# Main loop: the first state term of each chunk's scan output moves from the vector engine to the scalar engine, with a new handoff semaphore

A Trainium2 kernel in raw Bass, reviewed for correctness before it was run.

## The reference

~~~python
import numpy as np
import jax
import jax.numpy as jnp
def _softmax(x, axis=-1):
    return jax.nn.softmax(x, axis=axis)
def _gelu(x):
    return jax.nn.gelu(x, approximate=True)
def _silu(x):
    return jax.nn.silu(x)
def _sigmoid(x):
    return jax.nn.sigmoid(x)
def _layernorm(x, axis=-1, eps=1e-05):
    m = jnp.mean(x, axis=axis, keepdims=True)
    v = jnp.var(x, axis=axis, keepdims=True)
    return (x - m) / jnp.sqrt(v + eps)
def _scatter_add(tgt, idx, src, axis=0):
    return tgt.at[idx].add(src)
def _segment_sum(src, seg, n):
    return jax.ops.segment_sum(src, seg, n)
kernel_name = 'mk_recurrent_d1_jaxref_r4_f62941'
def setup_inputs(seed: int=0):
    np.random.seed(seed)
    _w = jnp.asarray
    def _L0_attn_setup():
        import jax, jax.numpy as jnp
        import numpy as np
        import math
        D_INNER, D_STATE, D_CONV, DT_RANK = (512, 16, 4, 128)
        B_SZ, T_LEN = (1, 512)
        def _ssm_forward(x, conv_w, conv_b, xproj_w, dtproj_w, dtproj_b, A_log, D_param):
            B, T, D = x.shape
            N = A_log.shape[1]
            k = conv_w.shape[-1]
            xc = jax.lax.conv_general_dilated(x.transpose(0, 2, 1), conv_w, window_strides=(1,), padding=[(k - 1, 0)], feature_group_count=D, dimension_numbers=('NCH', 'OIH', 'NCH'))
            xc = xc + conv_b[None, :, None]
            x_conv = jax.nn.silu(xc).transpose(0, 2, 1)
            proj = jnp.einsum('btd,pd->btp', x_conv, xproj_w)
            dt_in = proj[..., :DT_RANK]
            B_in = proj[..., DT_RANK:DT_RANK + N]
            C_in = proj[..., DT_RANK + N:]
            delta = jax.nn.softplus(jnp.einsum('btr,dr->btd', dt_in, dtproj_w) + dtproj_b)
            A = -jnp.exp(A_log)
            a = jnp.exp(delta[..., None] * A[None, None])
            b = delta[..., None] * B_in[:, :, None, :] * x_conv[..., None]
            def step(h, ab):
                a_t, b_t = ab
                h = a_t * h + b_t
                return (h, h)
            _, hs = jax.lax.scan(step, jnp.zeros((B, D, N), x.dtype), (a.transpose(1, 0, 2, 3), b.transpose(1, 0, 2, 3)))
            h_all = hs.transpose(1, 0, 2, 3)
            y = jnp.einsum('btdn,btn->btd', h_all, C_in) + x * D_param
            return y
        key = jax.random.key(seed)
        ks = jax.random.split(key, 8)
        x = jax.random.normal(ks[0], (B_SZ, T_LEN, D_INNER), jnp.float32)
        conv_w = jax.random.normal(ks[1], (D_INNER, 1, D_CONV), jnp.float32) * 0.3
        conv_b = jax.random.normal(ks[2], (D_INNER,), jnp.float32) * 0.1
        xproj_w = jax.random.normal(ks[3], (DT_RANK + 2 * D_STATE, D_INNER), jnp.float32) * (1.0 / math.sqrt(D_INNER))
        dtproj_w = jax.random.normal(ks[4], (D_INNER, DT_RANK), jnp.float32) * (1.0 / math.sqrt(DT_RANK))
        dt = jnp.exp(jax.random.uniform(ks[5], (D_INNER,)) * (math.log(0.1) - math.log(0.001)) + math.log(0.001))
        dtproj_b = dt + jnp.log(-jnp.expm1(-dt))
        A_log = jnp.broadcast_to(jnp.log(jnp.arange(1, D_STATE + 1, dtype=jnp.float32))[None, :], (D_INNER, D_STATE))
        D_param = jnp.ones((D_INNER,), jnp.float32)
        return {'x': x, 'conv_w': conv_w, 'conv_b': conv_b, 'xproj_w': xproj_w, 'dtproj_w': dtproj_w, 'dtproj_b': dtproj_b, 'A_log': A_log, 'D_param': D_param}
    _L0_attn_in = _L0_attn_setup()
    def _L0_ffn_setup():
        import jax, jax.numpy as jnp
        import numpy as np
        D_MODEL = 512
        HIDDEN = 4 * D_MODEL
        N_EXPERTS = 8
        TOP_K = 2
        CAP_FACTOR = 1.0
        key = jax.random.key(seed)
        ks = jax.random.split(key, 6)
        x = jax.random.normal(ks[0], (4, 512, D_MODEL), dtype=jnp.float32)
        wg = jax.random.normal(ks[1], (D_MODEL, N_EXPERTS), dtype=jnp.float32) * (1.0 / np.sqrt(D_MODEL))
        fc1_w = jax.random.normal(ks[2], (N_EXPERTS, D_MODEL, HIDDEN), dtype=jnp.float32) * 0.02
        fc1_b = jnp.zeros((N_EXPERTS, HIDDEN), dtype=jnp.float32)
        fc2_w = jax.random.normal(ks[3], (N_EXPERTS, HIDDEN, D_MODEL), dtype=jnp.float32) * 0.02
        fc2_b = jnp.zeros((N_EXPERTS, D_MODEL), dtype=jnp.float32)
        return {'x': x, 'wg': wg, 'fc1_w': fc1_w, 'fc1_b': fc1_b, 'fc2_w': fc2_w, 'fc2_b': fc2_b}
    _L0_ffn_in = _L0_ffn_setup()
    _d = {'L0_attn_x': _L0_attn_in['x'], 'L0_attn_conv_w': _L0_attn_in['conv_w'], 'L0_attn_conv_b': _L0_attn_in['conv_b'], 'L0_attn_xproj_w': _L0_attn_in['xproj_w'], 'L0_attn_dtproj_w': _L0_attn_in['dtproj_w'], 'L0_attn_dtproj_b': _L0_attn_in['dtproj_b'], 'L0_attn_A_log': _L0_attn_in['A_log'], 'L0_attn_D_param': _L0_attn_in['D_param'], 'L0_ffn_wg': _L0_ffn_in['wg'], 'L0_ffn_fc1_w': _L0_ffn_in['fc1_w'], 'L0_ffn_fc1_b': _L0_ffn_in['fc1_b'], 'L0_ffn_fc2_w': _L0_ffn_in['fc2_w'], 'L0_ffn_fc2_b': _L0_ffn_in['fc2_b']}
    _x0 = _d['L0_attn_x']
    _d['L0_attn_x'] = jax.random.normal(jax.random.fold_in(jax.random.key(seed), 1), (2, 2048, 512), dtype=_x0.dtype)
    del _x0
    return _d
def reference(L0_attn_x, L0_attn_conv_w, L0_attn_conv_b, L0_attn_xproj_w, L0_attn_dtproj_w, L0_attn_dtproj_b, L0_attn_A_log, L0_attn_D_param, L0_ffn_wg, L0_ffn_fc1_w, L0_ffn_fc1_b, L0_ffn_fc2_w, L0_ffn_fc2_b):
    def _L0_attn_ref(x, conv_w, conv_b, xproj_w, dtproj_w, dtproj_b, A_log, D_param):
        import jax, jax.numpy as jnp
        import numpy as np
        import math
        D_INNER, D_STATE, D_CONV, DT_RANK = (512, 16, 4, 128)
        B_SZ, T_LEN = (1, 512)
        def _ssm_forward(x, conv_w, conv_b, xproj_w, dtproj_w, dtproj_b, A_log, D_param):
            B, T, D = x.shape
            N = A_log.shape[1]
            k = conv_w.shape[-1]
            xc = jax.lax.conv_general_dilated(x.transpose(0, 2, 1), conv_w, window_strides=(1,), padding=[(k - 1, 0)], feature_group_count=D, dimension_numbers=('NCH', 'OIH', 'NCH'))
            xc = xc + conv_b[None, :, None]
            x_conv = jax.nn.silu(xc).transpose(0, 2, 1)
            proj = jnp.einsum('btd,pd->btp', x_conv, xproj_w)
            dt_in = proj[..., :DT_RANK]
            B_in = proj[..., DT_RANK:DT_RANK + N]
            C_in = proj[..., DT_RANK + N:]
            delta = jax.nn.softplus(jnp.einsum('btr,dr->btd', dt_in, dtproj_w) + dtproj_b)
            A = -jnp.exp(A_log)
            a = jnp.exp(delta[..., None] * A[None, None])
            b = delta[..., None] * B_in[:, :, None, :] * x_conv[..., None]
            def step(h, ab):
                a_t, b_t = ab
                h = a_t * h + b_t
                return (h, h)
            _, hs = jax.lax.scan(step, jnp.zeros((B, D, N), x.dtype), (a.transpose(1, 0, 2, 3), b.transpose(1, 0, 2, 3)))
            h_all = hs.transpose(1, 0, 2, 3)
            y = jnp.einsum('btdn,btn->btd', h_all, C_in) + x * D_param
            return y
        return _ssm_forward(x, conv_w, conv_b, xproj_w, dtproj_w, dtproj_b, A_log, D_param)
    def _L0_ffn_ref(x, wg, fc1_w, fc1_b, fc2_w, fc2_b):
        import jax, jax.numpy as jnp
        import numpy as np
        D_MODEL = 512
        HIDDEN = 4 * D_MODEL
        N_EXPERTS = 8
        TOP_K = 2
        CAP_FACTOR = 1.0
        B, L, D = x.shape
        S = B * L
        E = wg.shape[1]
        K = TOP_K
        C = int(K * S * CAP_FACTOR) // E
        xt = x.reshape(S, D)
        scores = jax.nn.softmax(xt.astype(jnp.float32) @ wg.astype(jnp.float32), axis=-1)
        gate_vals, idx = jax.lax.top_k(scores, K)
        gate_vals = gate_vals / jnp.clip(jnp.sum(gate_vals, axis=-1, keepdims=True), 1e-09)
        counts = jnp.zeros((E,), jnp.int32)
        disp = jnp.zeros((E, C, D), x.dtype)
        pos_safe_l, valid_l = ([], [])
        for s in range(K):
            mask = jax.nn.one_hot(idx[:, s], E, dtype=jnp.int32)
            loc = jnp.cumsum(mask, axis=0) - 1 + counts[None, :]
            pos = jnp.sum(loc * mask, axis=-1)
            counts = counts + jnp.sum(mask, axis=0)
            valid = pos < C
            pos_safe = jnp.where(valid, pos, 0)
            disp = disp.at[idx[:, s], pos_safe].add(xt * valid[:, None].astype(x.dtype))
            pos_safe_l.append(pos_safe)
            valid_l.append(valid)
        h = jax.nn.gelu(jnp.einsum('ecd,edh->ech', disp, fc1_w) + fc1_b[:, None, :], approximate=False)
        eo = jnp.einsum('ech,ehd->ecd', h, fc2_w) + fc2_b[:, None, :]
        y = jnp.zeros((S, D), x.dtype)
        for s in range(K):
            g = (gate_vals[:, s] * valid_l[s].astype(gate_vals.dtype)).astype(x.dtype)
            y = y + g[:, None] * eo[idx[:, s], pos_safe_l[s]]
        return y.reshape(B, L, D)
    x = L0_attn_x
    xn = _layernorm(x, axis=-1)
    s = _L0_attn_ref(xn, L0_attn_conv_w, L0_attn_conv_b, L0_attn_xproj_w, L0_attn_dtproj_w, L0_attn_dtproj_b, L0_attn_A_log, L0_attn_D_param)
    g = _silu(_L0_ffn_ref(xn, L0_ffn_wg, L0_ffn_fc1_w, L0_ffn_fc1_b, L0_ffn_fc2_w, L0_ffn_fc2_b))
    x = x + s * g
    return x
_drawn_inputs = setup_inputs
def setup_inputs(seed=0):
    import zlib
    import numpy as np
    out = dict(_drawn_inputs(seed))
    spreads = {'L0_attn_D_param': (1.0, 0.2), 'L0_ffn_fc1_b': (0.0, 0.1), 'L0_ffn_fc2_b': (0.0, 0.1)}
    factors = {}
    for name, (base, spread) in spreads.items():
        noise = np.random.default_rng([zlib.crc32(name.encode()), seed]).standard_normal(out[name].shape)
        drawn = base * np.exp(spread * noise) if base else spread * noise
        out[name] = jnp.asarray(drawn.astype(out[name].dtype))
    for name, factor in factors.items():
        out[name] = (out[name] * factor).astype(out[name].dtype)
    return out
~~~

## The kernel before

This version passed the check below.

Parts that the change does not touch are left out, as marked.

~~~python
from contextlib import ExitStack
import numpy as np
import concourse.bass as bass
from concourse import mybir
F32 = mybir.dt.float32
F32R = mybir.dt.float32r
I32 = mybir.dt.int32
ALU = mybir.AluOpType
ACT = mybir.ActivationFunctionType
AX = mybir.AxisListType.X
ds = bass.ds
P = 128
B, T, D = 2, 2048, 512
S = B * T
KT = D // P
N = 16
TAPS = 4
R = 128
E, HID = 8, 2048
CAP = 2 * S // E
CH = 512
NCH = S // CH
CPB = T // CH
TPC = CH // P
NT = S // P
TILES = CAP // P
QH = 512
NQ = HID // QH
HT = QH // P
HALO = TAPS - 1
EPS = 1e-5
TRASH = E * CAP
NPQ = N // NQ
C_TAP, C_CONVB, C_DTB, C_ALOG = 0, TAPS, TAPS + 1, TAPS + 2
class Scratch:
    def __init__(self, nc):
        def dram(name, shape):
            return nc.dram_tensor(name, shape, F32).ap()
# ... lines 39 to 45 left out
def memory(nc, ctx):
    def sb(name, shape, dt=F32):
        return ctx.enter_context(nc.sbuf_tensor(name, shape, dt))
    def psum(name, shape):
        return ctx.enter_context(nc.psum_tensor(name, shape, F32))
    def sems(prefix, names):
        return {n: ctx.enter_context(nc.semaphore(prefix + n)) for n in names.split()}
# ... lines 53 to 55 left out
def front(nc, a, dr, keep):
    with ExitStack() as ctx:
# ... lines 58 to 106 left out
        HALVES = (slice(0, KT // 2), slice(KT // 2, KT))
        FIRST_SCATTERS, NEXT_SCATTERS = 24, 7
        AHEAD = 2
# ... lines 110 to 115 left out
        def _(sp):
# ... lines 117 to 133 left out
            for u in range(2):
                store(NCH - 2 + u, u)
            sp.wait_ge(s_["cleared"], 1)
            sp.wait_ge(s_["consts"], 16 * len(consts))
            sp.dma_start(dr.slots[0:TRASH].rearrange("(e p j) k -> p e j k", p=P, j=TILES), vacant[:]).then_inc(s_["defaults"], 16)
# ... lines 139 to 163 left out
        def _(pe):
# ... lines 165 to 226 left out
            def turn_c(ch):
                pe.wait_ge(s_["bc_rows"], ch + 2)
                apart(pe, s_["pe_at"])
                for tb in range(TPC):
                    mm = pe.transpose(pX[:, 1, tb * 2 * N:(tb + 1) * 2 * N], bcrows[:, tb * P:(tb + 1) * P], ident[0:2 * N, 0:2 * N])
                mm.then_inc(s_["ct"], 1)
            pe.wait_ge(s_["placed"], 1)
            pe.wait_ge(s_["diag"], 1)
# ... lines 235 to 245 left out
        def _(act):
# ... lines 247 to 249 left out
            def copy_xT(ch):
                for kt in range(KT):
                    act.wait_ge(s_["xT"], KT * ch + KT + kt + 2)
                    act.activation(xnT[:, ds(ch, 1), kt, HALO:], pT[:, kt, :].unsqueeze(1), ACT.Copy)
                    act.activation(xnT[:, ds(ch + 1, 1), kt, 0:HALO], pT[:, kt, CH - HALO:].unsqueeze(1), ACT.Copy).then_inc(s_["xT_copied"], 1)
            def copy_lgT(ch):
                act.wait_ge(s_["lgT"], ch + 1)
                act.wait_ge(s_["lg"], ch + 1)
                act.activation(lgT[:], pX[0:E, 0, :], ACT.Copy).then_inc(s_["lgT_copied"], 1)
            def copy_lg(ch):
                act.wait_ge(s_["lg"], ch + 2)
                act.activation(logits[:, ds(TPC * ch, TPC), :], pX[:, 1, 0:TPC * E].rearrange("p (j e) -> p j e", e=E), ACT.Copy).then_inc(s_["lg_copied"], 1)
            copy_xT(0)
            with act.Fori(0, NCH - 1) as ch:
# ... lines 264 to 268 left out
            act.wait_ge(s_["consts"], 16 * len(consts))
            act.wait_ge(s_["cleared"], 1)
            act.wait_ge(s_["shifted"], 1)
            act.activation(rt[1][:], rt[0][:], ACT.Exp).then_inc(s_["exped"], 1)
# ... lines 273 to 283 left out
            def copy_projection(ch):
                act.wait_ge(s_["proj"], ch + 2)
                act.wait_ge(s_["dt"], KT * ch + 1)
                act.activation(dtin[:], pX[:, 0, :], ACT.Copy).then_inc(s_["dtin"], 1)
                act.wait_ge(s_["b_out"], 16 * ch + 16)
                act.activation(bcrows[:], pX[0:2 * N, 1, :], ACT.Copy).then_inc(s_["bc_rows"], 1)
            def copy_ct(ch):
                act.wait_ge(s_["ct"], ch + 1)
                apart(act, s_["act_at"])
                act.activation(keep["ct"][:, ds(TPC * ch, TPC), :], pX[:, 1, 0:TPC * 2 * N].rearrange("p (j n) -> p j n", n=2 * N)[:, :, N:], ACT.Copy).then_inc(s_["ct_copied"], 1)
            def softplus(ch):
                act.wait_ge(s_["soft"], 2 * ch + 2)
                for h in HALVES:
# ... lines 297 to 301 left out
                    act.wait_ge(s_["absz"], 2 * ch + h.stop // 2)
                    act.activation(za[:, h], za[:, h], ACT.Exp, scale=-1.0).then_inc(s_["expz"], 1)
                act.wait_ge(s_["expz"], 2 * ch + 2)
                act.wait_ge(s_["delta_out"], 16 * ch + 16)
# ... lines 306 to 325 left out
        def _(pool):
# ... lines 327 to 338 left out
            for ch in range(NCH):
                end = min(len(choices), FIRST_SCATTERS + ch * NEXT_SCATTERS)
                for s, t in choices[begin:end]:
                    pool.indirect_dma_start(dr.slots, bass.IndirectOffsetOnAxis(ap=place[:, s, t:t + 1], axis=0),
                                            entry[:, s, t, :], None).then_inc(s_["scattered"], 16)
                begin = end
                pool.wait_ge(s_["rounded"], 2 * ch + 1)
# ... lines 346 to 354 left out
                for n, h in enumerate(HALVES):
                    pool.wait_ge(s_["delta"], 2 * ch + n + 2)
                    pool.tensor_tensor(u_now[:, h], ln[:, h], xnT[:, ch, h, HALO:], ALU.mult).then_inc(s_["u_done"], 1)
            pool.wait_ge(s_["first_rows"], 16 * TPC)
        @block.vector
        def _(dve):
            dve.sem_inc(s_["normed"], 2)
            dve.sem_inc(s_["soft"], 2)
            dve.sem_inc(s_["delta"], 1)
            dve.memset(zeros[:], 0.0).then_inc(s_["cleared"], 1)
            def measure(ch, u, i):
                dve.wait_ge(s_[f"x_in{u}"], 16 * i + 16)
# ... lines 367 to 373 left out
                dve.wait_ge(s_["stats"], (TPC + 2) * ch + TPC + 1)
                dve.tensor_scalar(moments[:, u, :, 1], moments[:, u, :, 1], EPS, None, ALU.add).then_inc(s_["stats"], 1)
                dve.wait_ge(s_["stats"], (TPC + 2) * ch + TPC + 2)
                dve.sem_inc(s_["moments"], 1)
# ... lines 378 to 446 left out
            for s in range(2):
# ... lines 448 to 457 left out
                link(dve.tensor_tensor(c1[:], c1[:], c0[:], ALU.add))
                link(dve.tensor_scalar(c2[:], c0[:], float(CAP), None, ALU.is_le))
                link(dve.tensor_tensor(c1[:], c1[:], tokens[:, 1 + s, :], ALU.subtract))
                link(dve.tensor_tensor(c1[:], c1[:], c2[:], ALU.mult))
                link(dve.tensor_tensor(c1[:], c1[:], tokens[:, 1 + s, :], ALU.add))
                link(dve.tensor_copy(place[:, s, :], c1[:]))
            dve.sem_inc(s_["placed"], 1)
            dve.wait_ge(s_["neg_a"], 1)
            link(dve.tensor_scalar(keep["neg_a"][:], keep["neg_a"][:], -1.0, None, ALU.mult))
            def soft(ch):
                for n, h in enumerate(HALVES):
                    dve.wait_ge(s_["expz"], 2 * ch + n + 1)
                    dve.wait_ge(s_["delta"], 2 * ch + 1)
                    dve.tensor_scalar(back[:, h], za[:, h], 1.0, -1.0, ALU.add, ALU.add).then_inc(s_["rounded"], 1)
                h = HALVES[1]
                dve.wait_ge(s_["rounded"], 2 * ch + 2)
                dve.tensor_tensor(back[:, h], za[:, h], back[:, h], ALU.subtract).then_inc(s_["dropped_dve"], 1)
                for h in HALVES[::-1]:
                    dve.wait_ge(s_["dropped" if h.start == 0 else "dropped_dve"], ch + 1)
                    dve.scalar_tensor_tensor(out=back[:, h], in0=z[:, h], scalar=0.0, in1=back[:, h], op0=ALU.max, op1=ALU.add).then_inc(s_["soft"], 1)
                dve.wait_ge(s_["soft"], 2 * ch + 4)
                for n, h in enumerate(HALVES):
                    dve.wait_ge(s_["lnz"], 2 * ch + n + 1)
                    dve.tensor_tensor(ln[:, h], ln[:, h], back[:, h], ALU.add).then_inc(s_["delta"], 1)
            for ch in range(1, AHEAD):
                convolve(ch)
# ... lines 484 to 491 left out
            dve.tensor_copy(keep["gate"][:], filled[:, :, :, 1])
            dve.tensor_scalar(keep["row"][:, E], vacant[:, 0, :, 0], float(S - 1), None, ALU.min)
            dve.tensor_scalar(keep["row"][:, 0:E], filled[:, :, :, 0], float(S - 1), None, ALU.min).then_inc(s_["indexed"], 1)
            soft(NCH - 1)
            dve.wait_ge(s_["indexed"], 1)
def main_loop(nc, a, dr, keep):
    with ExitStack() as ctx:
        sb, psum, sems = memory(nc, ctx)
        ident = sb("m_ident", [P, P])
        raw, got = keep["raw"], keep["got"]
        w1h, w1l = sb("w1h", [P, KT, QH], F32R), sb("w1l", [P, KT, QH], F32R)
        w2h, w2l = sb("w2h", [P, HT, D], F32R), sb("w2l", [P, HT, D], F32R)
        xTh, xTl = sb("xTh", [P, KT, CAP], F32R), sb("xTl", [P, KT, CAP], F32R)
        hh, hl = sb("hh", [P, 2, HT, 512], F32R), sb("hl", [P, 2, HT, 512], F32R)
        part = sb("part", [P, TILES, D])
        b2 = sb("b2_sb", [P, D])
        row_now = sb("row_now", [P, TILES], I32)
        add_now = sb("add_now", [P, TILES], I32)
        u, delta = sb("u_sb", [P, KT, CH]), sb("delta_sb", [P, KT, CH])
        s_acc = sb("s_acc", [P, TPC, D])
        abuf = sb("a_sb", [P, NPQ, KT, CH])
        ub = sb("ub_sb", [P, 2, 2, CH])
        brow = sb("brow_sb", [P, 2, CH])
        state = sb("state", [P, N * KT])
        warm = sb("warm", [P, 2])
        pm = psum("pm", [P, 4, 512])
        pt = psum("pt", [P, 4, 512])
        s_ = sems("m_", """ident raw_in w_hi w_lo x_got0 x_got1 x_got2 x_got3 x_turned x_hi x_lo l1 gelu h_free l2
            acc_free exp h_turned summed bmul scan b_in0 b_in1 d_in u_in0 u_in1 s_out0 s_out1 s_out2 s_out3
            b2_in staged add_staged added0 added1 cleared biased carried act_at dve_at pool_at sp_at""")
        block = ctx.enter_context(nc.Block())
        STEPS = 16
        LAG = 4
        GROUPS = STEPS * NQ
        LATE = 6
        def groups(e, q, s):
            return GROUPS * e + STEPS * q + s - LAG
        def bank(s, last):
            return s % 4 if not last or s < 8 else 2 * (s - 8) % 4
        def chunks(eng, body):
            body(0)
            with eng.Fori(1, NCH - 1) as e:
                body(e)
            body(NCH - 1)
        def begins(e):
            return isinstance(e, int) and e == 0
        def ends(e):
            return isinstance(e, int) and e == NCH - 1
        def quarters(e, eng, quarter):
            quarter(e * NQ, 0, True, False)
            with eng.Fori(1, NQ - 1) as q:
                quarter(e * NQ + q, q, False, False)
            quarter(e * NQ + NQ - 1, NQ - 1, False, not ends(e))
        @block.sync
        def _(sp):
            sp.sem_inc(s_["raw_in"], 16)
            sp.dma_start(ident[:], a["ident"]).then_inc(s_["ident"], 16)
            def chunk(e):
# ... lines 550 to 553 left out
                def weights(it, which):
                    sp.wait_ge(s_["w_lo"], 2 * it + which + 1)
                    sp.wait_ge(s_["w_hi"], 2 * it + which + 1)
                    src = a["w1" if which == 0 else "w2"][ds(it, 1)].rearrange("o p f -> p (o f)")
                    sp.dma_start(raw[:], src).then_inc(s_["raw_in"], 16)
                def load_u(h):
                    sp.wait_ge(s_["bmul"], 8 * NQ * e + 3 + h)
                    sp.dma_start(u[:, 2 * h:2 * h + 2], dr.u[ds(e, 1), :, 2 * h:2 * h + 2, :].rearrange("o p k t -> p (o k) t")).then_inc(s_[f"u_in{h}"], 16)
                def store_s(tb):
                    sp.wait_ge(s_["summed"], GROUPS * e - LAG + 5 + tb)
                    apart(sp, s_["sp_at"])
                    sp.dma_start(dr.s[ds((e - 1) * CH + tb * P, P)], s_acc[:, tb, :]).then_inc(s_[f"s_out{tb}"], 16)
                def quarter(it, q, first, last):
                    if not (first and begins(e)):
                        weights(it, 0)
                    if first:
# ... lines 570 to 573 left out
                    if first:
                        load_u(1)
                        sp.wait_ge(s_["biased"], TILES * e + 1)
                        sp.dma_start(b2[:], a["fc2_b"][ds(e, 1)].to_broadcast([P, D])).then_inc(s_["b2_in"], 16)
                    weights(it, 1)
                    load_b(it, q, 1)
                    if first and not begins(e):
                        for tb in range(TPC):
                            store_s(tb)
                    for m in range(2, NPQ):
                        load_b(it, q, m)
                quarters(e, sp, quarter)
            chunks(sp, chunk)
            for tb in range(TPC):
                sp.wait_ge(s_["summed"], GROUPS * NCH - LAG + 5 + tb)
                sp.dma_start(dr.s[(NCH - 1) * CH + tb * P:(NCH - 1) * CH + (tb + 1) * P], s_acc[:, tb, :]).then_inc(s_[f"s_out{tb}"], 16)
            for tb in range(TPC):
                sp.wait_ge(s_[f"s_out{tb}"], 16 * NCH + 16)
        @block.tensor
        def _(pe):
# ... lines 594 to 607 left out
            def turn_h(e, q, s, first, last):
                m, tb = (s - LAG) // 4 % NPQ, (s - LAG) % 4
                g = groups(e, q, s)
                if tb == 0:
                    pe.wait_ge(s_["scan"], 8 * (e * NQ + q) + 2 * ((s - LAG) // 4) + 4)
                if first and s < 4:
                    if s % 2 == 0:
                        pe.wait_ge(s_["summed"], groups(e, q, -2 + s // 2) + 5)
                    else:
                        pe.wait_ge(s_["x_lo"], TILES * e + 6 + s // 2 + 3)
                elif last and s >= 8:
                    pe.wait_ge(s_["summed"], groups(e, q, 4 + 2 * (s - 8) if s < 10 else s - 2) + 5)
                else:
                    pe.wait_ge(s_["summed"], g + 1)
                for kt in range(KT):
                    mm = pe.transpose(pt[:, bank(s, last), kt * P:(kt + 1) * P], abuf[:, m, kt, tb * P:(tb + 1) * P], ident[:])
                mm.then_inc(s_["h_turned"], 1)
            for t in range(TPC):
                turn_x(0, t, pm[:, t, :])
            def chunk(e):
                def quarter(it, q, first, last):
                    def step(s):
                        if not (first and begins(e) and s < LAG):
                            turn_h(e, q, s, first, last)
                    pe.wait_ge(s_["w_lo"], 2 * it + 2)
                    for s in range(8):
                        g, j = s // 4, s % 4
                        if first and j == 0:
                            pe.wait_ge(s_["x_lo"], TILES * e + 4 * g + 6)
                        if s < 4:
                            pe.wait_ge(s_["acc_free"], 8 * it + s + 5)
                        else:
                            pe.wait_ge(s_["h_free"], 8 * it + s - 3)
                        for kt in range(KT):
# ... lines 642 to 644 left out
                        mm.then_inc(s_["l1"], 1)
                        if first and begins(e) and s < 2:
                            for t in (TPC + 2 * s, TPC + 2 * s + 1):
                                turn_x(0, t, pt[:, t - TPC, :])
                        step(s)
                    pe.wait_ge(s_["w_lo"], 2 * it + 3)
                    for t in range(TILES):
                        g, c = t // 4, (t % 4) * P
                        if t < 4:
                            pe.wait_ge(s_["h_free"], 8 * it + 5 + t)
                        else:
                            pe.wait_ge(s_["acc_free"], 8 * it + t - 4 + 9)
                        for j in range(HT):
# ... lines 658 to 660 left out
                        step(8 + t)
                        if last:
                            if t < 2:
                                pe.wait_ge(s_["summed"], groups(e, q, 5 + 2 * t) + 5)
                            else:
                                pe.wait_ge(s_["x_lo"], TILES * (e + 1) + t - 2 + 3)
                            turn_x(e + 1, t, pt[:, (1 + 2 * t) % 4, :])
                quarters(e, pe, quarter)
            chunks(pe, chunk)
            for s in range(LAG):
                turn_h(NCH, 0, s, False, False)
        @block.scalar
        def _(act):
            act.sem_inc(s_["w_hi"], 1)
            act.sem_inc(s_["exp"], 1)
            act.wait_ge(s_["cleared"], 1)
            def split_x(e, t, bank):
                act.wait_ge(s_["x_turned"], TILES * e + t + 5)
                act.activation(xTh[:, :, t * P:(t + 1) * P], bank.rearrange("p (k s) -> p k s", k=KT), ACT.Copy).then_inc(s_["x_hi"], 1)
            def split_w(it, which):
                hi = w1h if which == 0 else w2h
                act.wait_ge(s_["raw_in"], 16 * (2 * it + which) + 16)
                act.wait_ge(s_["l1" if which == 0 else "l2"], 8 * it + 1)
                act.activation(hi[:].rearrange("p k f -> p (k f)"), raw[:], ACT.Copy).then_inc(s_["w_hi"], 1)
            def going(e):
                return keep["going"][:, ds(e, 1)]
            def chunk(e):
                def bias_part(t):
                    if t % 4 == 0:
                        act.wait_ge(s_[f"added{t // 4}"], 64 * e + 64)
                        act.wait_ge(s_["b2_in"], 16 * e + 16)
                        apart(act, s_["act_at"])
                    gate = keep["gate"][:].rearrange("p e j -> p (e j)")[:, ds(TILES * e + t, 1)]
                    act.activation(part[:, t, :], b2[:], ACT.Copy, scale=gate).then_inc(s_["biased"], 1)
                def quarter(it, q, first, last):
                    def exp(i):
                        m, h = i // 2, i % 2
                        if h == 0 and not (first and begins(e)):
                            act.wait_ge(s_["h_turned"], 16 * it + 4 * m - 12)
                            apart(act, s_["act_at"])
                            ends = abuf[:, m, :, CH - 1:CH]
                            if first:
                                act.activation(state[:, (N - NPQ + m) * KT:(N - NPQ + m + 1) * KT].unsqueeze(2), ends, ACT.Copy,
                                               scale=going(e)).then_inc(s_["carried"], 1)
                            else:
                                act.activation(state[:, ds(q * NPQ * KT + (m - NPQ) * KT, KT)].unsqueeze(2), ends, ACT.Copy,
                                               scale=going(e + 1)).then_inc(s_["carried"], 1)
                            act.wait_ge(s_["h_turned"], 16 * it + 4 * m - 12)
                            act.wait_ge(s_["carried"], 4 * it + m - 3)
                        for k in range(2):
                            kt = 2 * h + k
                            col = (q * NPQ + m) * KT + kt
                            op = act.activation(abuf[:, m, kt, :], delta[:, kt, :], ACT.Exp,
                                                scale=keep["neg_a"][:].rearrange("p n k -> p (n k)")[:, ds(col, 1)])
                        op.then_inc(s_["exp"], 1)
                    if not (first and begins(e)):
                        split_w(it, 0)
                    tokens = first and not begins(e)
                    lag = 2 if tokens else 0
                    for i in range(LATE + lag):
                        if tokens:
                            split_x(e, i, pt[:, (1 + 2 * i) % 4, :])
                        if first and i == lag:
                            act.wait_ge(s_["d_in"], 16 * e + 16)
                        if i >= lag:
                            exp(i - lag)
                        if first and begins(e) and i == 1:
                            for t in range(TPC, TILES):
                                split_x(0, t, pt[:, t - TPC, :])
                    act.activation(warm[:, 1:2], warm[:, 0:1], ACT.Gelu)
                    for g in range(2):
                        for j in range(HT):
                            act.wait_ge(s_["l1"], 8 * it + 4 * g + j + 2)
                            apart(act, s_["act_at"])
                            bias = keep["b1"][:, ds(4 * it + j, 1)]
                            act.activation(hh[:, g, j, :], pm[:, j, :], ACT.Gelu, bias=bias)
                            act.activation(pm[:, j, :], pm[:, j, :], ACT.Gelu, bias=bias).then_inc(s_["gelu"], 1)
                            if g == 0 and j == 1:
                                split_w(it, 1)
                        if g == 0:
                            for i in range(LATE, 8):
                                exp(i)
                    if first:
                        for t in range(TILES):
                            bias_part(t)
                quarters(e, act, quarter)
            split_w(0, 0)
            for t in range(TPC):
                split_x(0, t, pm[:, t, :])
            chunks(act, chunk)
        @block.gpsimd
        def _(pool):
            pool.sem_inc(s_["w_lo"], 1)
            pool.sem_inc(s_["bmul"], 4)
            def stage_rows(e):
                pool.wait_ge(s_["x_turned"], TILES * e + 4)
                pool.tensor_copy(row_now[:], keep["row"][:, ds(e, 1), :].rearrange("p o j -> p (o j)")).then_inc(s_["staged"], 1)
            def gather(e, t):
                pool.wait_ge(s_["staged"], e + 1)
                pool.wait_ge(s_["x_turned"], TILES * e + t + 1)
                apart(pool, s_["pool_at"])
                pool.indirect_dma_start(got[:, t % 4, :], None, dr.xn, bass.IndirectOffsetOnAxis(ap=row_now[:, t:t + 1], axis=0)).then_inc(s_[f"x_got{t % 4}"], 16)
            def stage_adds(e):
                pool.wait_ge(s_["acc_free"], 8 * NQ * e + 8)
                pool.tensor_copy(add_now[:], keep["add_row"][:, ds(e, 1), :].rearrange("p o j -> p (o j)")).then_inc(s_["add_staged"], 1)
                pool.wait_ge(s_["add_staged"], e + 1)
                apart(pool, s_["pool_at"])
            def add_tile(t):
                pool.indirect_dma_start(dr.y, bass.IndirectOffsetOnAxis(ap=add_now[:, t:t + 1], axis=0), part[:, t, :], None,
                                        compute_op=ALU.add).then_inc(s_[f"added{t // 4}"], 16)
            LOWS = {0: (0, 1), 2: (1, 0), 3: (1, 1)}
            ADDS = {1: (0, 1), 2: (2, 3), 3: (4,), 4: (5, 6), 5: (7,)}
            GATHERS = {1: (0, 1), 2: (2,), 3: (3,), 5: (4, 5), 6: (6,), 7: (7,)}
            stage_rows(0)
            def chunk(e):
                def quarter(it, q, first, last):
# ... lines 777 to 784 left out
                    low(0, 0)
                    if first and begins(e):
                        gather(0, TPC)
                        low(0, 1)
                        for t in range(TPC + 1, TILES):
                            gather(0, t)
                    for i in range(8):
                        m, h = i // 2, i % 2
                        if first and i < 2:
                            pool.wait_ge(s_[f"u_in{i}"], 16 * e + 16)
                        if h == 0:
                            pool.wait_ge(s_[f"b_in{m % 2}"], 16 * (2 * it + m // 2) + 16)
                        pool.wait_ge(s_["scan"], 8 * it + i + 1)
                        pool.tensor_tensor(ub[:, h], u[:, 2 * h:2 * h + 2, :], brow[:, m % 2:m % 2 + 1, :].to_broadcast([P, 2, CH]), ALU.mult).then_inc(s_["bmul"], 1)
                        if i in LOWS and not (first and begins(e) and i == 0):
                            low(*LOWS[i])
                        if first:
                            if i == 1:
                                if begins(e):
                                    pool.wait_ge(s_["cleared"], 3)
                                stage_adds(e)
                            for t in ADDS.get(i, ()):
# ... lines 807 to 810 left out
                            for t in GATHERS.get(i, ()):
                                gather(e + 1, t)
                quarters(e, pool, quarter)
            chunks(pool, chunk)
            pool.tensor_copy(add_now[:], keep["add_row"][:, NCH, :]).then_inc(s_["add_staged"], 1)
            pool.wait_ge(s_["add_staged"], NCH + 1)
            for t in range(TILES):
                pool.wait_ge(s_["acc_free"], 8 * NQ * NCH + t + 1)
                add_tile(t)
            for g in range(2):
                pool.wait_ge(s_[f"added{g}"], 64 * (NCH + 1))
        @block.vector
        def _(dve):
            dve.memset(warm[:], 0.0).then_inc(s_["cleared"], 1)
            dve.memset(state[:], 0.0).then_inc(s_["cleared"], 1)
            dve.wait_ge(s_["cleared"], 2)
            for name, credits in (("x_lo", 2), ("acc_free", 8), ("scan", 2), ("summed", 4), ("biased", 1),
                                  ("s_out0", 16), ("s_out1", 16), ("s_out2", 16), ("s_out3", 16)):
                dve.sem_inc(s_[name], credits)
            def low_x(e, t, bank):
                dve.wait_ge(s_["x_hi"], TILES * e + t + 1)
                dve.tensor_tensor(xTl[:, :, t * P:(t + 1) * P], bank.rearrange("p (k s) -> p k s", k=KT),
                                  xTh[:, :, t * P:(t + 1) * P].bitcast(F32), ALU.subtract).then_inc(s_["x_lo"], 1)
            def sum_up(e, q, s, first, last):
                n, tb, g = (s - LAG) // 4, (s - LAG) % 4, groups(e, q, s)
                dve.wait_ge(s_["h_turned"], g + 1)
                dve.wait_ge(s_["summed"], g + 1)
                starts = first and n == 0
                behind = first and n < 0
                c = keep["ct"][:].rearrange("p t n -> p (t n)")
                if behind:
                    c = c[:, ds((TPC * (e - 1) + tb) * N + N + n, 1)]
                else:
                    c = c[:, ds((TPC * e + tb) * N + q * NPQ + n, 1)]
                h, acc = pt[:, bank(s, last), :], s_acc[:, tb, :]
                if starts:
                    dve.wait_ge(s_[f"s_out{tb}"], 16 * e + 16)
                    dve.tensor_scalar(acc, h, c, None, ALU.mult).then_inc(s_["summed"], 1)
                else:
                    dve.scalar_tensor_tensor(out=acc, in0=h, scalar=c, in1=acc, op0=ALU.mult, op1=ALU.add).then_inc(s_["summed"], 1)
            for t in range(TPC):
                low_x(0, t, pm[:, t, :])
            dve.memset(part[:], 0.0).then_inc(s_["cleared"], 1)
            dve.wait_ge(s_["cleared"], 3)
            def chunk(e):
                def low_h(it, s):
                    g, j = s // 4, s % 4
                    dve.wait_ge(s_["gelu"], 8 * it + s + 1)
                    dve.tensor_tensor(hl[:, g, j, :], pm[:, j, :], hh[:, g, j, :].bitcast(F32), ALU.subtract).then_inc(s_["h_free"], 1)
                def add_part(it, t, first):
                    gate = keep["gate"][:].rearrange("p e j -> p (e j)")[:, ds(8 * e + t, 1)]
                    if first:
                        dve.wait_ge(s_["biased"], TILES * e + t + 2)
                    dve.wait_ge(s_["l2"], 8 * it + t + 2)
                    dve.scalar_tensor_tensor(out=part[:, t, :], in0=pm[:, t % 4, :], scalar=gate, in1=part[:, t, :],
                                             op0=ALU.mult, op1=ALU.add).then_inc(s_["acc_free"], 1)
                def quarter(it, q, first, last):
                    def scans(i):
                        m, h = i // 2, i % 2
                        dve.wait_ge(s_["exp"], 8 * it + i + 2)
                        dve.wait_ge(s_["bmul"], 8 * it + i + 5)
                        for k in range(2):
                            col = (q * NPQ + m) * KT + 2 * h + k
                            op = dve.tensor_tensor_scan(abuf[:, m, 2 * h + k, :], abuf[:, m, 2 * h + k, :], ub[:, h, k, :],
                                                        state[:, ds(col, 1)], ALU.mult, ALU.add)
                        op.then_inc(s_["scan"], 1)
                    for s in range(STEPS):
                        if s % 2 == 0:
                            scans(s // 2)
                        if s >= 8:
                            add_part(it, s - 8, first)
                        if not (first and begins(e) and s < LAG):
                            sum_up(e, q, s, first, last)
                        if s < 8:
                            low_h(it, s)
                            if first and begins(e) and s < 2:
                                for t in (TPC + 2 * s, TPC + 2 * s + 1):
                                    low_x(0, t, pt[:, t - TPC, :])
                        elif last:
                            low_x(e + 1, s - 8, pt[:, (1 + 2 * (s - 8)) % 4, :])
                quarters(e, dve, quarter)
            chunks(dve, chunk)
            for s in range(LAG):
                sum_up(NCH, 0, s, True, False)
def tail(nc, a, dr, keep, out):
    with ExitStack() as ctx:
        sb, psum, sems = memory(nc, ctx)
        TPP = 2
        RING = 11
        PC, NP = TPP * P, NT // TPP
        d_row, shift = sb("t_D", [P, D]), sb("t_shift", [P, NT])
        s, y, x, o = (sb(f"t_{n}", [P, RING, TPP, D]) for n in "syxo")
        parts = " ".join(f"xs{p} y{p}" for p in range(NP)) + " out0 out1 out2 out3 out4 outs"
        s_ = sems("t_", f"consts {parts} shift silu xn skip whole gated sum")
        block = ctx.enter_context(nc.Block())
        @block.sync
        def _(sp):
            sp.dma_start(d_row[:], a["D"].to_broadcast([P, D])).then_inc(s_["consts"], 16)
            def load(p):
                u, c, half = p % RING, p // 2, p % 2
                rows = slice(p * PC, (p + 1) * PC)
                sp.dma_start(x[:, u], a["x"][c, :, TPP * half:TPP * (half + 1), :]).then_inc(s_[f"xs{p}"], 16)
                sp.dma_start(s[:, u], dr.s[rows].rearrange("(j p) d -> p j d", p=P)).then_inc(s_[f"xs{p}"], 16)
                sp.dma_start(y[:, u], dr.y[rows].rearrange("(j p) d -> p j d", p=P)).then_inc(s_[f"y{p}"], 16)
            def store(p):
                sp.wait_ge(s_["sum"], p + 1)
                sp.dma_start(out[p].rearrange("(j p) d -> p j d", p=P), o[:, p % RING]).then_inc(s_[f"out{p}" if p < NP - RING else "outs"], 16)
            for p in range(RING):
                load(p)
# ... lines 920 to 927 left out
        def _(act):
            act.wait_ge(s_["shift"], 1)
            def normalise(p):
# ... lines 931 to 934 left out
                for j in range(TPP):
                    t = TPP * p + j
                    op = act.activation(o[:, u, j, :], x[:, u, j, :], ACT.Identity, bias=shift[:, t:t + 1],
                                        scale=keep["rstd"][:].rearrange("p c j -> p (c j)")[:, t:t + 1])
                op.then_inc(s_["xn"], 1)
            def silu(p):
# ... lines 941 to 947 left out
        def _(dve):
            mean, rstd = (keep[k][:].rearrange("p c j -> p (c j)") for k in ("mean", "rstd"))
            dve.scalar_tensor_tensor(out=shift[:], in0=mean, scalar=-1.0, in1=rstd, op0=ALU.mult, op1=ALU.mult).then_inc(s_["shift"], 1)
            dve.wait_ge(s_["consts"], 16)
            for p in range(NP):
                u = p % RING
                dve.wait_ge(s_["xn"], p + 1)
                dve.tensor_tensor(o[:, u], o[:, u], d_row[:].unsqueeze(1).to_broadcast([P, TPP, D]), ALU.mult).then_inc(s_["skip"], 1)
                dve.wait_ge(s_["skip"], p + 1)
                dve.tensor_tensor(o[:, u], o[:, u], s[:, u], ALU.add).then_inc(s_["whole"], 1)
                dve.wait_ge(s_["whole"], p + 1)
                dve.wait_ge(s_["silu"], p + 1)
                dve.tensor_tensor(o[:, u], o[:, u], y[:, u], ALU.mult).then_inc(s_["gated"], 1)
                dve.wait_ge(s_["gated"], p + 1)
                dve.tensor_tensor(o[:, u], o[:, u], x[:, u], ALU.add).then_inc(s_["sum"], 1)
def build(nc, a, out):
    dr = Scratch(nc)
# ... lines 965 to 1020 left out
def kernel(**inputs):
# ... lines 1022 to 1027 left out
    for name, value in given.items():
        value = np.ascontiguousarray(value)
        arrays[f"in_{name}"] = value
        aps[name] = nc.dram_tensor(f"in_{name}", value.shape, mybir.dt.from_np(value.dtype), kind="ExternalInput").ap()
    out = nc.dram_tensor("out", (NT // 2, 2 * P, D), F32, kind="ExternalOutput").ap()
# ... lines 1033 to 1036 left out
~~~

## The change

For each chunk, the first of the sixteen terms summed into `s_acc` is a plain scaled copy of a transposed PSUM bank. The change gives that copy to the scalar engine as `start_sum`, after each second-group Gelu of the chunk's first quarter, to take four full-width operations off the busier vector engine. The scalar engine reports on `begun`. The vector engine waits for that and raises `summed` itself, so every other user of `summed` keeps its numbering.

~~~diff
--- before.py
+++ after.py
@@ -517,9 +517,9 @@
         pm = psum("pm", [P, 4, 512])
         pt = psum("pt", [P, 4, 512])
         s_ = sems("m_", """ident raw_in w_hi w_lo x_got0 x_got1 x_got2 x_got3 x_turned x_hi x_lo l1 gelu h_free l2
             acc_free exp h_turned summed bmul scan b_in0 b_in1 d_in u_in0 u_in1 s_out0 s_out1 s_out2 s_out3
-            b2_in staged add_staged added0 added1 cleared biased carried act_at dve_at pool_at sp_at""")
+            b2_in staged add_staged added0 added1 cleared biased begun carried act_at dve_at pool_at sp_at""")
         block = ctx.enter_context(nc.Block())
         STEPS = 16
         LAG = 4
         GROUPS = STEPS * NQ
@@ -684,8 +684,13 @@
                 act.activation(hi[:].rearrange("p k f -> p (k f)"), raw[:], ACT.Copy).then_inc(s_["w_hi"], 1)
             def going(e):
                 return keep["going"][:, ds(e, 1)]
             def chunk(e):
+                def start_sum(tb):
+                    act.wait_ge(s_["h_turned"], groups(e, 0, LAG + tb) + 1)
+                    act.wait_ge(s_[f"s_out{tb}"], 16 * e + 16)
+                    c = keep["ct"][:].rearrange("p t n -> p (t n)")[:, ds((TPC * e + tb) * N, 1)]
+                    act.activation(s_acc[:, tb, :], pt[:, tb, :], ACT.Copy, scale=c).then_inc(s_["begun"], 1)
                 def bias_part(t):
                     if t % 4 == 0:
                         act.wait_ge(s_[f"added{t // 4}"], 64 * e + 64)
                         act.wait_ge(s_["b2_in"], 16 * e + 16)
@@ -736,8 +741,10 @@
                             act.activation(hh[:, g, j, :], pm[:, j, :], ACT.Gelu, bias=bias)
                             act.activation(pm[:, j, :], pm[:, j, :], ACT.Gelu, bias=bias).then_inc(s_["gelu"], 1)
                             if g == 0 and j == 1:
                                 split_w(it, 1)
+                            if g == 1 and first:
+                                start_sum(j)
                         if g == 0:
                             for i in range(LATE, 8):
                                 exp(i)
                     if first:
@@ -834,21 +841,16 @@
             def sum_up(e, q, s, first, last):
                 n, tb, g = (s - LAG) // 4, (s - LAG) % 4, groups(e, q, s)
                 dve.wait_ge(s_["h_turned"], g + 1)
                 dve.wait_ge(s_["summed"], g + 1)
-                starts = first and n == 0
                 behind = first and n < 0
                 c = keep["ct"][:].rearrange("p t n -> p (t n)")
                 if behind:
                     c = c[:, ds((TPC * (e - 1) + tb) * N + N + n, 1)]
                 else:
                     c = c[:, ds((TPC * e + tb) * N + q * NPQ + n, 1)]
                 h, acc = pt[:, bank(s, last), :], s_acc[:, tb, :]
-                if starts:
-                    dve.wait_ge(s_[f"s_out{tb}"], 16 * e + 16)
-                    dve.tensor_scalar(acc, h, c, None, ALU.mult).then_inc(s_["summed"], 1)
-                else:
-                    dve.scalar_tensor_tensor(out=acc, in0=h, scalar=c, in1=acc, op0=ALU.mult, op1=ALU.add).then_inc(s_["summed"], 1)
+                dve.scalar_tensor_tensor(out=acc, in0=h, scalar=c, in1=acc, op0=ALU.mult, op1=ALU.add).then_inc(s_["summed"], 1)
             for t in range(TPC):
                 low_x(0, t, pm[:, t, :])
             dve.memset(part[:], 0.0).then_inc(s_["cleared"], 1)
             dve.wait_ge(s_["cleared"], 3)
@@ -878,12 +880,16 @@
                         if s % 2 == 0:
                             scans(s // 2)
                         if s >= 8:
                             add_part(it, s - 8, first)
-                        if not (first and begins(e) and s < LAG):
+                        begun = first and LAG <= s < 2 * LAG
+                        if not (first and begins(e) and s < LAG) and not begun:
                             sum_up(e, q, s, first, last)
                         if s < 8:
                             low_h(it, s)
+                            if begun:
+                                dve.wait_ge(s_["begun"], TPC * e + s - LAG + 1)
+                                dve.sem_inc(s_["summed"], 1)
                             if first and begins(e) and s < 2:
                                 for t in (TPC + 2 * s, TPC + 2 * s + 1):
                                     low_x(0, t, pt[:, t - TPC, :])
                         elif last:
~~~

## The check

The check is the build for the chip, then a run in the instruction-level simulator with its race detector on. The run must end, and the outputs must be finite and agree with the reference within bounds. The ways it can end:

A. it passes
B. a data race: two accesses to the same memory (SBUF, PSUM or DRAM) that nothing orders, a PSUM bank conflict among them
C. a semaphore race: a wait that different increments can meet, or an increment or clear that is not ordered with a wait and can change what the wait sees
D. deadlock or hang: instructions wait on each other for ever, whether the build finds the cycle, the simulator stops, or the run times out
E. NaN or inf turns up in an output or on the way
F. wrong values: finite, but they differ from the reference by more than the check allows
G. a read of memory that was never written or still holds another tile's data, or an access out of bounds
H. the build refuses the kernel: no space, an operand or instruction that the hardware rules do not allow, or a check of the builder such as low-precision accumulation
I. the chip stops the program with an error

## The review, before the run

Numbering: `groups(e, 0, LAG + tb)` is 64e+tb, and `summed` starts with 4 credits. The "behind" operations at s=0..3 have indices 64e-4..64e-1. The four moved terms are 64e..64e+3.

**Counts.** `begun` rises four times per chunk. The wait `TPC * e + s - LAG + 1` asks for 4e+1..4e+4, which matches. `summed` still gains one per group, 64 per chunk. Safe.

**Indices and banks.** For s=4..7 in the first quarter, `bank(s, False)` is s%4, so `pt[:, tb, :]` is the right bank. The column `(TPC * e + tb) * N` equals the old one at q=0, n=0. Copy with a per-partition scale is already used in `bias_part`. All 512 columns are written, so chunk 0 reads nothing unwritten. Safe.

**`s_acc` reuse.** `start_sum` waits `s_out{tb}` at 16e+16, which is the credit plus e stores. The vector engine's next use, at s=8+tb, follows its wait on `begun`. Safe.

**PSUM reuse.** `turn_h` at s=8+tb waits `summed` at 64e+5+tb. At most 64e+4 can come from credits and older operations, so it needs tb+1 of the new increments, and each follows `begun`. The scalar read is therefore finished. Safe.

**Deadlock.** `start_sum(0)` needs `turn_h(4)`, which needs `scan` at 8it+4 and `summed` at 64e+1. The vector engine supplies both by s=2. `store_s(3)` needs only the operation at s=3. Loads for m=2 come after the stores and are first consumed at s=8. No cycle found.

**Who increments `summed`, and in what order.** This deserves the least trust. Until now, after the credits, every increment was a `then_inc` on a vector operation, and these complete in order. The change mixes in a bare `dve.sem_inc(s_["summed"], 1)`. The PSUM page of the Trainium skill states that semaphore operations run on the sequencer, which waits for earlier engine work to be dispatched, not completed. The kernel follows that elsewhere: `measure` waits on `stats` before `dve.sem_inc(s_["moments"], 1)`. Here the wait is on `begun`, so that wait must prove the older `summed` increments have landed.

At s=4 for e≥1, `begun` for tb=0 implies:
- `h_turned` at 64e+1, hence `scan` at 8it+4. That proves `scans(1)`, and by completion order `sum_up` at s=0 and s=1.
- `l1` of step 4, hence `h_free` at 8it+1, which is only `low_h(0)`.
- `s_out0`, hence `summed` at 64e+1, which is only the s=0 operation.

The other waits before it (`exp`, `bmul`, `gelu`) reach no later vector operation. The increments of `sum_up` at s=2 and s=3 remain unordered with the first `sem_inc`. The second is no better, since step 5 proves only `low_h(1)`. The third still leaves s=3 open.

One kind of wait is exposed. `store_s(3)` waits `summed` at 64e+4, meant to be met by the s=3 operation. Credits and operations through s=2 give 64e+3, and the first `sem_inc` would make 64e+4. By ordering alone, the store could read `s_acc[:, 3, :]` while s=3 still writes it. `turn_h` at s=6 and s=7 is not exposed: there `h_free` at 8it+s-3, awaited first, proves by completion order the `sum_up` at s-4, which settles the count and protects the bank.

In time, four vector operations lie between `sum_up(3)` and the first `sem_inc`, so values will probably be right. A detector working from ordering should still object that different increments can meet one wait. A `dve.wait_ge` on `summed` at 64e+4 before the first `sem_inc` would close it. If the detector treats all increments from one engine as ordered, the version passes.

**Build.** One more semaphore is cheap. `start_sum` omits `apart`, whose body is not shown, but the Exp operations also follow waits without it.

Chances: A 0.36, B 0.07, C 0.48, D 0.03, E 0.01, F 0.01, G 0.01, H 0.03, I 0.00

Forecast: C.

## The result

The version failed with a semaphore race.

~~~text
SemaphoreRace: DVE (I-8527) increments semaphore 178:m_summed from 68 to 69 and is not ordered after SP (I-1897)'s wait for it >= 67, which can be met by DVE (I-8486) (incremented it to 67) and also by this update: on hardware the wait may pass after either.
~~~

## The repair

A later version passed the same check. Against the failing version:

~~~diff
--- before.py
+++ after.py
@@ -882,18 +882,19 @@
                         if s >= 8:
                             add_part(it, s - 8, first)
                         begun = first and LAG <= s < 2 * LAG
                         if not (first and begins(e) and s < LAG) and not begun:
                             sum_up(e, q, s, first, last)
                         if s < 8:
                             low_h(it, s)
                             if begun:
                                 dve.wait_ge(s_["begun"], TPC * e + s - LAG + 1)
+                                dve.wait_ge(s_["summed"], groups(e, q, s) + 4)
                                 dve.sem_inc(s_["summed"], 1)
                             if first and begins(e) and s < 2:
                                 for t in (TPC + 2 * s, TPC + 2 * s + 1):
                                     low_x(0, t, pt[:, t - TPC, :])
                         elif last:
                             low_x(e + 1, s - 8, pt[:, (1 + 2 * (s - 8)) % 4, :])
                 quarters(e, dve, quarter)
             chunks(dve, chunk)
             for s in range(LAG):
~~~

## Why

The fault is the bare `dve.sem_inc(s_["summed"], 1)`, guarded only by `dve.wait_ge(s_["begun"], TPC * e + s - LAG + 1)`. It replaced an increment attached to a vector instruction.

**Counting the message out.** `summed` starts with 4 credits, and the operation of index g raises it from g+4 to g+5. Chunk 0 covers indices 0 to 59: the s<LAG steps of its first quarter are skipped, and indices 0 to 3 are now the bare increments. Chunk 1 then begins:
- `sum_up` at s=0: 64 to 65.
- `sum_up` at s=1: 65 to 66.
- `sum_up` at s=2: 66 to 67.
- `sum_up` at s=3: 67 to 68.
- the first bare increment, at s=4: 68 to 69.

So I-8527 is the first `sem_inc` of chunk 1 and I-8486 is `sum_up` at s=2. `store_s` waits for `GROUPS * e - LAG + 5 + tb`, which at e=1 is 65+tb. The SP wait for 67 is therefore `store_s(2)`.

**Why two increments can meet it.** The bare increment follows the `begun` report for tb=0. That report proves `turn_h` at s=4, which waits for `scan` at 8it+4. `scans(1)` has then finished, and with it the vector operations before it, `sum_up` at s=0 and s=1. Through `s_out0` it also proves the s=0 sum. Nothing in the chain reaches `sum_up` at s=2 or s=3. With `summed` at 66, an early `sem_inc` would make 67, and SP would store `s_acc[:, 2, :]` before the s=2 addition had finished. Nor does the first `sem_inc` come after SP's wait: of the stores it needs only `s_out0`, and `store_s(0)` precedes `store_s(2)` on SP.

The version before the change passed. There all increments after the credits were `then_inc` on vector instructions.

**The repair.** Its one added line is `dve.wait_ge(s_["summed"], groups(e, q, s) + 4)`. At s=4 it asks for 64e+4, which needs every increment up to `sum_up` at s=3. The bare increment then cannot stand in for an unfinished sum. This supplies a missing order, so it is a cure and not a way of silencing the check.

By arithmetic the wait does work only at s=4 in chunks e≥1. In chunk 0 the four credits already meet it at s=4. At s=5, 6 and 7 it asks for 64e+5, 64e+6 and 64e+7, which the preceding bare increments have already supplied. A repair with the wait at s=4 alone is not run.

The repair leaves `start_sum`, its column of `ct`, its `s_out` wait, the `begun` counts and the shortened `sum_up` unchanged, and that version passed. None of them had to change for the check to pass.

The evidence does not settle whether the race would have changed a value in the failing run, nor whether the checker would also have reported `store_s(3)`, since only one message is shown.

## On a chip

It could do harm: the Trainium skill's PSUM page says that semaphore operations run on the sequencer, which waits only for dispatch of earlier engine work, so `summed` could rise early and SP could store `s_acc[:, 2, :]` or `s_acc[:, 3, :]` unfinished. The code makes the window narrow, because four vector operations lie between `sum_up` at s=3 and the first `sem_inc` and the scalar copy must finish as well. No chip run is shown.

## The review in hindsight

The forecast was right in letter and cause. The deciding step was to ask what `begun` proves about older increments and to conclude that "the increments of `sum_up` at s=2 and s=3 remain unordered with the first `sem_inc`". The wait it proposed, `summed` at 64e+4 before the first `sem_inc`, is what the repair amounts to at s=4.

One flaw is real. Among the stores the review worked out only `store_s(3)`, whereas the tool named `store_s(2)`. Its own finding that s=2 was unordered already exposed that wait: credits and operations through s=1 give 64e+2, and one early increment makes 64e+3, the value `store_s(2)` asks for.

It also left open whether the detector "treats all increments from one engine as ordered". The run shows that this one does not do so for a bare `sem_inc` after engine-attached increments.

## What to carry to other kernels

When an engine instruction that carried `then_inc` is replaced by a bare `sem_inc` on the same semaphore, check that the earlier engine-attached increments have completed, since program order alone does not show it. List what the guarding wait proves, and compare it with every older increment that a waiter on that semaphore still counts on. If a gap remains, one cure is to wait on the semaphore itself, at the value it must have just before the bare increment, after checking that no other increment can supply that value.
